# A change to a kernel

A Trainium2 kernel in raw Bass. Each change is traced through the code before it is run; then its result is given, and at the end why.

## The kernel

This version passes the check below. Parts that the changes do not touch are left out, as marked.

~~~python
from contextlib import ExitStack
import concourse.bass as bass
from concourse import mybir
F32 = mybir.dt.float32
BF16 = mybir.dt.bfloat16
I32 = mybir.dt.int32
ALU = mybir.AluOpType
ACT = mybir.ActivationFunctionType
AX = mybir.AxisListType
P = 128
B, T, C = 8, 512, 128
HEADS, DH = 16, 8
E, HID = 8, 512
MB = 2
NT = B * T // P
TB = T // P
STEPS = B // MB
MT = NT // MB
GROUPS = ((0, 2 * TB), (2 * TB, NT - 2 * TB))
EC = T // 2
HC = HID // P
G = 4
NG = HEADS // G
PARTS = 3
# ... lines 25 to 27 left out
COPIES = (PARTS, 2 * PARTS - 1)
# ... lines 29 to 32 left out
class Tokens:
    def __init__(self, eng):
        self.eng, self.counts = eng, {}
    def next(self, sem, n=1):
        key = id(sem)
        count = self.counts.get(key, (sem, 0))[1] + n
        self.counts[key] = (sem, count)
        return count
    def settle(self):
        for sem, count in self.counts.values():
            self.eng.sem_inc(sem, -count)
        self.counts = {}
def rsqrt_newton(link, dve, y, t, a, steps):
    link(dve.tensor_scalar(t.bitcast(I32), a.bitcast(I32), 1, None, ALU.logical_shift_right))
    link(dve.tensor_scalar(y.bitcast(I32), t.bitcast(I32), -1, RSQRT_SEED, ALU.mult, ALU.add))
    for _ in range(steps):
        link(dve.tensor_tensor(t, y, y, ALU.mult))
        link(dve.tensor_tensor(t, t, a, ALU.mult))
        link(dve.tensor_scalar(t, t, -0.5, 1.5, ALU.mult, ALU.add))
        link(dve.tensor_tensor(y, y, t, ALU.mult))
def row_sum(link, dve, total, s16, s8, s4, s2, src):
    add = dve.tensor_tensor
    link(dve.tensor_reduce(s16, src.rearrange("p n (k l) -> p n l k", l=16), AX.X, ALU.add))
    v = s16.rearrange("p n (a b l) -> p n a b l", a=2, b=2)
    link(add(s8, v[:, :, :, 0, :], v[:, :, :, 1, :], ALU.add))
    link(add(s4, s8[:, :, 0, :], s8[:, :, 1, :], ALU.add))
    v = s4.rearrange("p n (a b) -> p n a b", b=2)
    link(add(s2, v[:, :, :, 0], v[:, :, :, 1], ALU.add))
    link(add(total, s2[:, :, 0], s2[:, :, 1], ALU.add))
# ... lines 62 to 64 left out
def build_program(nc, ctx, x, wq, wk, wv, wattn, wnext, w1, w2, cols, rows, out):
    def sb(name, shape, dt=F32, where=ctx):
        return where.enter_context(nc.sbuf_tensor(name, shape, dt))
    def sem(name):
        return ctx.enter_context(nc.semaphore(name))
    x_tiles = x.rearrange("b (n p) c -> p (b n) c", p=P)
    out_tiles = out.rearrange("b (n p) c -> p (b n) c", p=P)
    q_dram = nc.dram_tensor("q_scratch", (B, PARTS, DH, HEADS, T), BF16, kind="Internal").ap()
    k_dram = nc.dram_tensor("k_scratch", (B, 2 * PARTS - 1, DH, HEADS, T), BF16, kind="Internal").ap()
    mask_dram = nc.dram_tensor("mask_scratch", (NT, P), BF16, kind="Internal").ap()
    x_all = sb("x_all", [P, NT, C])
    xn_all = sb("xn_all", [P, NT, C])
    gate_all = sb("gate_all", [P, NT, C])
    v_all = sb("v_all", [P, NT, HEADS * VW])
    zero_all = sb("zero_all", [P, NT])
    live_all = sb("live_all", [P, NT])
    ones_b = sb("ones_b", [PARTS, T], BF16)
    ident = sb("ident", [P, P])
    ident_b = sb("ident_b", [P, P], BF16)
# ... lines 84 to 89 stand in the diff
    assert NG * G * T == 2 * E * HID == 2 * E * HC * C
    w1_sb = w1_room[:, :].rearrange("p (e h) -> p e h", e=E)
    w2_sb = w2_room[:, :].rearrange("p (e j d) -> p e j d", e=E, j=HC)
    def stack_of(room):
        return room[:, :].bitcast(BF16).rearrange("p (g h t) -> p g h t", g=NG, h=G)
# ... lines 95 to 100 stand in the diff
        src = q_dram[bass.ds(b, 1), :, :, G * g:G * g + G, :].rearrange("b p d h t -> (b p d) (h t)")
        for r in range(PARTS):
            sp.dma_start(qx[par][PARTS * DH * r:PARTS * DH * (r + 1), g].rearrange("p h t -> p (h t)"),
                         src).then_inc(stack_in[par][g], 16)
    def load_keys(sp, b, par, g):
        for r in range(PARTS):
# ... lines 107 to 121 stand in the diff
        wq_sb, wk_sb, wv_sb = s1("wq_sb", [P, C]), s1("wk_sb", [P, C]), s1("wv_sb", [P, C])
        wattn_sb, wnext_sb = s1("wattn_sb", [P, C]), s1("wnext_sb", [P, C])
        cols_sb = s1("cols_sb", [P, cols.shape[1]])
# ... lines 125 to 127 left out
        ones_p = s1("ones_p", [P, P], BF16)
        bias_rest = s1("bias_rest", [P, 2, C])
        bias_part = s1("bias_part", [P, PARTS, 2, C], BF16)
        bias_rows = s1("bias_rows", [P, 2, C], BF16)
        s16, s8, s4 = s1("s16", [P, NT, 16]), s1("s8", [P, NT, 2, 4]), s1("s4", [P, NT, 4])
        s2 = s1("s2", [P, NT, 2])
        win = s1("win", [P, NT, 4])
        small = s1("small", [P, 16, NT])
        cen, work = xn_all, gate_all
        quo = s1("quo", [P, TB, C])
        qhi = s1("qhi", [P, TB, C])
        qlo = s1("qlo", [P, TB, C])
        xl_st = s1("xl_st", [P, 2, TB, C])
        shift = s1("shift", [P, NT])
        xnT = s1("xnT", [P, 2, T])
        xlT = s1("xlT", [P, T])
        xaT = s1("xaT", [P, T])
        hid = s1("hid", [P, 2, HC, EC])
# ... lines 146 to 154 stand in the diff
        x_in = [sem(f"x_in{k}") for k in range(len(GROUPS))]
        rows_in, bias_ready = sem("rows_in"), sem("bias_ready")
        pool_self = sem("pool_self")
        w_in, w_ffn_in = sem("w_in"), sem("w_ffn_in")
        blank, consts = sem("blank"), sem("consts")
        dve_self, act_self = sem("dve_self"), sem("act_self")
        xn_ready, sums_ready = sem("xn_ready"), sem("sums_ready")
        lanes_ready, seeds_ready = sem("lanes_ready"), sem("seeds_ready")
        xl_ready = sem("xl_ready")
        trx_done, trl_done = sem("trx_done"), sem("trl_done")
        q_done, k_done, v_done = sem("q_done"), sem("k_done"), sem("v_done")
        xa_done, h_done, eo_done, next_done = sem("xa_done"), sem("h_done"), sem("eo_done"), sem("next_done")
        w2_done = sem("w2_done")
# ... lines 168 to 176 stand in the diff
        mean, var, a, y, t, s, sh, sl, r, nr, rem, v2, y2, t2 = (small[:, k, :] for k in range(14))
        with nc.Block() as block:
            @block.sync
            def _(sp):
                for k, (t0, n) in enumerate(GROUPS):
                    sp.dma_start(x_all[:, t0:t0 + n, :], x_tiles[:, t0:t0 + n, :]).then_inc(x_in[k], 16)
                    if k == 0:
                        sp.dma_start(rows_sb[:, :, :],
                                     rows.unsqueeze(0).broadcast_to([P, 4, C])).then_inc(rows_in, 16)
                    if k == 1:
                        for dst, src in ((wq_sb, wq), (wk_sb, wk), (wattn_sb, wattn), (wv_sb, wv), (wnext_sb, wnext)):
                            sp.dma_start(dst[:, :], src).then_inc(w_in, 16)
# ... lines 189 to 192 left out
                tok = Tokens(sp)
                for i in range(B):
                    for o in range(2):
# ... lines 196 to 216 stand in the diff
                pool.memset(ident_b[:, :], 0.0).then_inc(blank, 1)
                pool.memset(causal[:, :], 0.0).then_inc(blank, 1)
                pool.memset(causalT[:, :], 0.0).then_inc(blank, 1)
# ... lines 220 to 223 left out
                for t in (ident, ident_b):
# ... lines 225 to 227 left out
                                   pattern=[[-1, P]], channel_multiplier=1).then_inc(blank, 1)
                pool.affine_select(out=causalT[:, :], in_=causalT[:, :], compare_op=ALU.is_ge, fill=-BIG, base=0,
                                   pattern=[[1, P]], channel_multiplier=-1).then_inc(blank, 1)
# ... lines 231 to 237 stand in the diff
                    ins.then_inc(pool_self, 1)
                    pool.wait_ge(pool_self, chain[0])
                pool.wait_ge(rows_in, 16)
                both = rows_sb[:, 0:2, :]
                link(pool.tensor_copy(bias_part[:, 0], both))
                link(pool.tensor_tensor(bias_rest[:, :, :], both, bias_part[:, 0], ALU.subtract))
                link(pool.tensor_copy(bias_part[:, 1], bias_rest[:, :, :]))
                link(pool.tensor_tensor(bias_part[:, 2], bias_rest[:, :, :], bias_part[:, 1], ALU.subtract))
                for p in range(PARTS):
                    on_p = slice(32 * p, 32 * p + 1)
                    link(pool.tensor_copy(bias_rows[on_p, :, :], bias_part[on_p, p]))
                pool.sem_inc(bias_ready, 1)
                tt = pool.tensor_tensor
                def second_roots(tok, group):
                    at = slice(group[0], group[0] + group[1])
                    pool.wait_ge(seeds_ready, tok.next(seeds_ready))
                    for _ in range(3):
                        link(tt(t2[:, at], y2[:, at], y2[:, at], ALU.mult))
                        link(tt(t2[:, at], t2[:, at], v2[:, at], ALU.mult))
                        link(pool.tensor_scalar(t2[:, at], t2[:, at], -0.5, 1.5, ALU.mult, ALU.add))
                        link(tt(y2[:, at], y2[:, at], t2[:, at], ALU.mult))
                def totals(tok, i):
                    at = slice(TB * i, TB * i + TB)
                    pool.wait_ge(lanes_ready, tok.next(lanes_ready))
                    v = s16[:, at, :].rearrange("p n (a b l) -> p n a b l", a=2, b=2)
                    link(tt(s8[:, at, :, :], v[:, :, :, 0, :], v[:, :, :, 1, :], ALU.add))
                    link(tt(s4[:, at, :], s8[:, at, 0, :], s8[:, at, 1, :], ALU.add))
                    v = s4[:, at, :].rearrange("p n (a b) -> p n a b", b=2)
                    link(tt(s2[:, at, :], v[:, :, :, 0], v[:, :, :, 1], ALU.add))
                    link(tt(rem[:, at], s2[:, at, 0], s2[:, at, 1], ALU.add))
                    link(pool.tensor_scalar(shift[:, at], rem[:, at], -1.0 / C, None, ALU.mult))
                    link(tt(shift[:, at], shift[:, at], y2[:, at], ALU.mult))
                    pool.sem_inc(sums_ready, 1)
                tok = Tokens(pool)
                for i in range(B):
                    if i == 0:
                        second_roots(tok, GROUPS[0])
# ... lines 275 to 280 stand in the diff
                chain = [0]
                def link(ins):
                    chain[0] += 1
# ... lines 284 to 295 stand in the diff
                                           AX.X, ALU.add))
                    link(tt(var[:, at], win[:, at, 0], win[:, at, 1], ALU.add))
                    link(tt(var[:, at], var[:, at], win[:, at, 2], ALU.add))
                    link(tt(var[:, at], var[:, at], win[:, at, 3], ALU.add))
                    link(dve.tensor_scalar(a[:, at], var[:, at], 1.0 / C, 1e-5, ALU.mult, ALU.add))
                def roots(group):
                    at = slice(group[0], group[0] + group[1])
# ... lines 303 to 306 left out
                    link(tt(sl_, s_, sh_, ALU.subtract))
                    link(tt(t_, sh_, sh_, ALU.mult))
                    link(tt(rem_, a_, t_, ALU.subtract))
                    link(tt(t_, sh_, sl_, ALU.mult))
                    link(dve.scalar_tensor_tensor(out=rem_, in0=t_, scalar=-2.0, in1=rem_, op0=ALU.mult, op1=ALU.add))
                    link(tt(t_, sl_, sl_, ALU.mult))
                    link(tt(rem_, rem_, t_, ALU.subtract))
                    link(tt(t_, rem_, y_, ALU.mult))
                    link(dve.scalar_tensor_tensor(out=s_, in0=t_, scalar=0.5, in1=s_, op0=ALU.mult, op1=ALU.add))
                    link(dve.tensor_scalar(sh_.bitcast(I32), s_.bitcast(I32), TOP12, None, ALU.bitwise_and))
                    link(tt(sl_, s_, sh_, ALU.subtract))
                    link(dve.reciprocal(r_, s_))
                    link(dve.tensor_scalar(nr_, r_, -1.0, None, ALU.mult))
                def quotients(i):
                    tiles = slice(TB * i, TB * i + TB)
                    cu, wu = cen[:, tiles, :], work[:, tiles, :]
                    link(tt(quo[:, :, :], cu, r[:, tiles].unsqueeze(2).broadcast_to([P, TB, C]), ALU.mult))
                    link(dve.tensor_scalar(qhi[:, :, :].bitcast(I32), quo[:, :, :].bitcast(I32), TOP12, None, ALU.bitwise_and))
                    link(tt(qlo[:, :, :], quo[:, :, :], qhi[:, :, :], ALU.subtract))
                    for in0, by, in1, op, dst in (
                            (qhi, sh, cu, ALU.subtract, wu), (qlo, sh, wu, ALU.add, wu),
                            (qhi, sl, wu, ALU.add, wu), (qlo, sl, wu, ALU.add, wu),
                            (wu, nr, quo, ALU.add, xn_all[:, tiles, :])):
                        for k in range(TB):
                            at = TB * i + k
                            ins = dve.scalar_tensor_tensor(out=dst[:, k, :], in0=in0[:, k, :], scalar=by[:, at:at + 1],
                                                           in1=in1[:, k, :], op0=ALU.mult, op1=op)
                        link(ins)
                    dve.sem_inc(xn_ready, 1)
                def second_seeds(group):
                    at = slice(group[0], group[0] + group[1])
                    link(dve.tensor_scalar(v2[:, at], var[:, at], 1.0 / C, None, ALU.mult))
                    link(tt(v2[:, at], v2[:, at], r[:, at], ALU.mult))
                    link(tt(v2[:, at], v2[:, at], r[:, at], ALU.mult))
                    link(dve.tensor_scalar(v2[:, at], v2[:, at], 1e-5, None, ALU.add))
                    rsqrt_newton(link, dve, y2[:, at], t2[:, at], v2[:, at], 0)
                    dve.sem_inc(seeds_ready, 1)
                def sums(i):
                    tiles = slice(TB * i, TB * i + TB)
                    dve.tensor_reduce(s16[:, tiles, :], xn_all[:, tiles, :].rearrange("p n (k l) -> p n l k", l=16),
                                      AX.X, ALU.add).then_inc(lanes_ready, 1)
                def masks():
                    dve.wait_ge(sums_ready, B)
# ... lines 350 to 373 stand in the diff
                second_seeds(GROUPS[0])
                sums(0)
# ... lines 376 to 405 stand in the diff
                        ins = act.activation(xl_st[:, i % 2, k, :], xn_all[:, TB * i + k, :], ACT.Identity,
                                             bias=shift[:, TB * i + k:TB * i + k + 1],
                                             scale=y2[:, TB * i + k:TB * i + k + 1])
                    ins.then_inc(xl_ready, 1)
                def norm_out(tok, n):
                    act.wait_ge(trx_done, tok.next(trx_done))
                    act.activation(xnT[:, n % 2, :], banks[:, TRX, :], ACT.Copy).then_inc(xnT_ready, 1)
                def second_out(tok):
                    act.wait_ge(trl_done, tok.next(trl_done))
                    act.activation(xlT[:, :], banks[:, TRL, :], ACT.Identity, bias=ln_bias,
                                   scale=ln_scale).then_inc(xlT_ready, 1)
# ... lines 417 to 431 stand in the diff
                second_out(tok)
                product_out(tok)
                for i in range(B):
                    n, last = i % STEPS, i == B - 1
                    for o, bias, done in ((0, bq, q_done), (1, bk, k_done)):
# ... lines 437 to 449 stand in the diff
                            if j % 2 == 0:
                                act.wait_ge(h_done, tok.next(h_done))
                            ins = act.activation(hid[:, h, j, :],
                                                 banks[:, bank + j // 2, EC * (j % 2):EC * (j % 2) + EC],
# ... lines 454 to 465 stand in the diff
                        ins = act.activation(eoT[:, EC * h:EC * h + EC], banks[:, XB, EC * h:EC * h + EC],
                                             ACT.Identity, bias=b2[2 * n + h])
                    ins.then_inc(eoT_ready, 1)
# ... lines 469 to 475 stand in the diff
                pe.wait_ge(w_in, 16 * 6)
                pe.wait_ge(consts, 2)
                def normed(tok, i):
                    pe.wait_ge(xn_ready, tok.next(xn_ready))
                    for k in range(TB):
                        ins = pe.transpose(banks[:, TRX, P * k:P * k + P], xn_all[:, TB * i + k, :], ident[:, :])
                    ins.then_inc(trx_done, 1)
                def second_normed(tok, i):
                    pe.wait_ge(xl_ready, tok.next(xl_ready))
                    for k in range(TB):
                        ins = pe.transpose(banks[:, TRL, P * k:P * k + P], xl_st[:, i % 2, k, :], ident[:, :])
                    ins.then_inc(trl_done, 1)
                def attn_product(tok, n):
                    pe.wait_ge(xlT_ready, tok.next(xlT_ready))
                    mm(banks[:, XB, :], wattn_sb[:, :], xlT[:, :], start=True, stop=False)
                    pe.wait_ge(xnT_ready, tok.next(xnT_ready))
                    mm(banks[:, XB, :], ident[:, :], xnT[:, n % 2, :], start=False, stop=True).then_inc(xa_done, 1)
# ... lines 493 to 496 left out
                def bias_first(row):
                    return mm(banks[:, VB, :], ones_p[:, :],
                              bias_rows[:, row:row + 1, :].broadcast_to([P, TB, C]), start=True, stop=False)
                def next_product():
                    pe.wait_ge(eoT_ready, tok.next(eoT_ready))
                    bias_first(1).then_inc(w2_done, 1)
                    for k in range(TB):
                        ins = mm(banks[:, VB, P * k:P * k + P], eoT[:, P * k:P * k + P], wnext_sb[:, :],
                                 start=False, stop=(k == TB - 1))
                    ins.then_inc(next_done, 1)
                for i in range(B):
                    n = i % STEPS
                    xT = xnT[:, n % 2, :]
                    mm(banks[:, QB, :], wq_sb[:, :], xT, start=True, stop=True).then_inc(q_done, 1)
                    mm(banks[:, KB, :], wk_sb[:, :], xT, start=True, stop=True).then_inc(k_done, 1)
                    pe.wait_ge(vb_free, tok.next(vb_free))
                    if i == 0:
                        pe.wait_ge(bias_ready, 1)
                    bias_first(0)
                    for k in range(TB):
# ... lines 517 to 522 stand in the diff
                    for h in range(2):
                        bank = H0B if h == 0 else QB
                        if h == 1:
                            pe.wait_ge(vb_free, tok.next(vb_free))
                        for j in range(HC):
                            ins = mm(banks[:, bank + j // 2, EC * (j % 2):EC * (j % 2) + EC],
                                     w1_sb[:, 2 * n + h, P * j:P * j + P], xaT[:, EC * h:EC * h + EC],
# ... lines 530 to 539 stand in the diff
                            ins = mm(banks[:, XB, EC * h:EC * h + EC], w2_sb[:, 2 * n + h, j, :],
                                     hid[:, h, j, :], start=(j == 0), stop=(j == HC - 1))
                    ins.then_inc(eo_done, 1)
                    if i < B - 1:
# ... lines 544 to 546 left out
                    if i < B - 1:
                        attn_product(tok, i + 1)
    with ExitStack() as two:
        def s2b(name, shape, dt=F32):
            return sb(name, shape, dt, two)
# ... lines 552 to 558 stand in the diff
        vg = s2b("vg", [P, NG, TB, G, VP])
        pt = s2b("pt", [P, PT0[TB]])
        mx = s2b("mx", [P, 2, G, TB])
        mneg = s2b("mneg", [P, 2, G * TB])
        mparts = s2b("mparts", [P, 2, P], BF16)
        mT = s2b("mT", [PARTS * G * TB, 2, P], BF16)
        ots = s2b("ots", [P, T])
        rec = s2b("rec", [P, TB, G, 2])
        att = s2b("att", [P, TB, C])
        res = s2b("res", [P, TB, C])
        seed = s2b("seed", [P, 2, TB])
# ... lines 570 to 580 stand in the diff
            "mparts_ready", "mt_done", "mT_ready", "misc_free"))
        st_done, exp_done, p_free = sem("st_done"), sem("exp_done"), sem("p_free")
        ot_done, ots_ready, otr_done = sem("ot_done"), sem("ots_ready"), sem("otr_done")
# ... lines 584 to 589 stand in the diff
            def _(sp):
                def maxima(tok, par, g):
                    sp.wait_ge(mT_ready, tok.next(mT_ready))
                    sp.dma_start(qx[par][MROW + 1:STACK, g].rearrange("p h (n t) -> p (h n) t", t=P),
                                 mT[:, g % 2, :]).then_inc(mrow_in[g % 2], 16)
# ... lines 595 to 601 stand in the diff
                        if g < NG - 1:
                            maxima(tok, par, g + 1)
                        elif not last:
                            maxima(tok, 1 - par, 0)
                        if not last:
                            load(b + 1, 1 - par, g)
                        if g == 3 and not first:
                            store(tok, b - 1)
                    if last:
# ... lines 611 to 615 left out
                def store(tok, b):
# ... lines 617 to 619 left out
                    sp.sem_inc(out_free, 1)
                tok = Tokens(sp)
                maxima(tok, 0, 0)
                for b in range(B):
                    batch(tok, b)
            @block.gpsimd
            def _(pool):
                pool.sem_inc(out_free, 1)
                tt = pool.tensor_tensor
                chain = [0]
                def link(ins):
                    chain[0] += 1
                    ins.then_inc(pool_self, 1)
                    pool.wait_ge(pool_self, chain[0])
                def maxima(tok, u):
                    pool.wait_ge(mx_ready, tok.next(mx_ready))
                    part = [mparts[:, u % 2, G * TB * p:G * TB * (p + 1)] for p in range(PARTS)]
                    link(pool.tensor_scalar(mneg[:, 0], mx[:, u % 2].rearrange("p h n -> p (h n)"), -1.0, None, ALU.mult))
                    link(pool.tensor_copy(part[0], mneg[:, 0]))
                    link(tt(mneg[:, 1], mneg[:, 0], part[0], ALU.subtract))
                    link(pool.tensor_copy(part[1], mneg[:, 1]))
                    tt(part[2], mneg[:, 1], part[1], ALU.subtract).then_inc(mparts_ready, 1)
                def values_in(b, g):
                    pool.tensor_copy(vg[:, g, :, :, VW * (g % 2):VW * (g % 2 + 1)],
                                     v_all[:, b * TB:b * TB + TB, G * VW * g:G * VW * (g + 1)].rearrange(
                                         "p n (h w) -> p n h w", w=VW))
                def normalise(tok):
                    var, y = seed[:, 0], seed[:, 1]
                    pool.wait_ge(stats_ready, tok.next(stats_ready))
                    for _ in range(3):
                        link(tt(newton[:, :], y, y, ALU.mult))
                        link(tt(newton[:, :], newton[:, :], var, ALU.mult))
                        link(pool.tensor_scalar(newton[:, :], newton[:, :], -0.5, 1.5, ALU.mult, ALU.add))
                        link(tt(y, y, newton[:, :], ALU.mult))
# ... lines 654 to 672 stand in the diff
                    for g in range(NG):
                        if not (last and g >= NG - 2):
                            maxima(tok, g + 2)
                        if g == 0 and not first:
                            values_in(b, NG - 1)
                        if g > 0 and not last:
                            values_in(b + 1, g - 1)
# ... lines 680 to 687 stand in the diff
                    values_in(0, g)
                link(pool.memset(mparts[:, :, :], 0.0))
                tok = Tokens(pool)
                for u in range(2):
                    maxima(tok, u)
                for b in range(B):
                    batch(tok, b)
            @block.vector
            def _(dve):
                chain = [0]
                def link(ins):
                    chain[0] += 1
                    ins.then_inc(dve_self, 1)
                    dve.wait_ge(dve_self, chain[0])
                tt = dve.tensor_tensor
                def chunk(tok, u, c):
                    q, heads = SCHUNKS[c]
                    w = P * (q + 1)
                    dve.wait_ge(s_done, tok.next(s_done))
                    ins = dve.tensor_reduce(mx[:, u % 2, heads[0]:heads[-1] + 1, q],
                                            banks[:, S0 + c % RING, 0:w * len(heads)].rearrange(
                                                "p (h k) -> p h k", k=w), AX.X, ALU.max)
                    if c + 1 < len(SCHUNKS):
                        ins.then_inc(s_free, 1)
                    else:
                        link(ins)
                        dve.sem_inc(s_free, 1)
                        dve.sem_inc(mx_ready, 1)
                def attended(tok, b, pair):
                    dve.wait_ge(otr_done, tok.next(otr_done))
                    v = banks[:, MISC, :].rearrange("p (n j w) -> p n j w", n=TB, j=G)[:, :, :, 0:VP].rearrange(
# ... lines 719 to 728 left out
                    dve.sem_inc(misc_free, 1)
                def last_rows():
# ... lines 731 to 733 left out
                    for k in range(0, TB, 2):
# ... lines 735 to 739 left out
                        link(tt(res[:, two, :], res[:, two, :], mix[:, 0, two, :], ALU.mult))
                        tt(mixed[:, two, :], res[:, two, :], mix[:, 1, two, :], ALU.add).then_inc(half_out, 1)
                def batch_stats(tok, b, piece):
                    if piece == 0:
                        dve.wait_ge(res_free, tok.next(res_free))
                        link(tt(res[:, :, :], att[:, :, :], xn_all[:, bass.ds(b * TB, TB), :], ALU.add))
# ... lines 746 to 753 left out
                    if piece == 3:
                        link(dve.tensor_scalar(seed[:, 0], aggr[:, :, 1], 1e-8, None, ALU.add))
                        rsqrt_newton(link, dve, seed[:, 1], bits[:, :], seed[:, 0], 0)
                        dve.sem_inc(stats_ready, 1)
                def batch(tok, b):
                    first, last = b == 0, b == B - 1
                    for g in range(NG):
                        for c in range(NCH):
                            if not (last and g >= NG - 2):
# ... lines 763 to 765 left out
                            if not first:
# ... lines 767 to 770 left out
                                        batch_stats(tok, b - 1, piece)
                    if last:
                        attended(tok, b, 1)
# ... lines 774 to 781 stand in the diff
                tok = Tokens(dve)
                for u in range(2):
                    for c in range(NCH):
                        chunk(tok, u, c)
                for b in range(B):
                    batch(tok, b)
            @block.scalar
            def _(act):
                def maxima(tok, u):
                    act.wait_ge(mt_done, tok.next(mt_done))
                    act.activation(mT[:, u % 2, :], banks[:, MISC, :].bitcast(BF16)[0:PARTS * G * TB, 0:P],
                                   ACT.Copy).then_inc(act_self, 1)
# ... lines 794 to 799 stand in the diff
                def weights(k, h0, nh):
                    n = T - P * k
                    return pt[:, PT0[k] + h0 * n:PT0[k] + (h0 + nh) * n]
                def batch(tok, b):
                    first, last = b == 0, b == B - 1
                    for g in range(NG):
                        for j, (k, heads) in enumerate(KCHUNKS):
# ... lines 807 to 809 left out
                            act.activation(weights(k, heads[0], len(heads)),
                                           banks[:, ST0 + j % RING, 0:(T - P * k) * len(heads)],
                                           ACT.Exp, scale=SCALE).then_inc(exp_done, 1)
                            if j == 3 and g % 2 == 0 and not (first and g == 0):
# ... lines 814 to 822 stand in the diff
                for b in range(B):
                    batch(tok, b)
            @block.tensor
            def _(pe):
                mm = pe.matmul
                def chunk(tok, par, u, c):
                    q, heads = SCHUNKS[c]
                    g, w = u % NG, P * (q + 1)
                    by = par if u < NG else 1 - par
                    pe.wait_ge(s_free, tok.next(s_free))
                    for i, h in enumerate(heads):
                        o = banks[:, S0 + c % RING, w * i:w * i + w]
                        mm(o, qx[by][0:MROW + 1, g, h, P * q:P * q + P], kx[by][0:MROW + 1, g, h, 0:w],
                           start=True, stop=False)
                        ins = mm(o[:, w - P:w], ident_b[:, :], causal[:, :], start=False, stop=True)
                    ins.then_inc(s_done, 1)
                def maxima(tok, u):
                    pe.wait_ge(mparts_ready, tok.next(mparts_ready))
                    pe.wait_ge(misc_free, tok.next(misc_free))
                    pe.transpose(banks[:, MISC, :].bitcast(BF16)[:, 0:P], mparts[:, u % 2],
                                 ident_b[:, :]).then_inc(mt_done, 1)
                def keys(tok, par, g, j):
                    k, heads = KCHUNKS[j]
                    n = T - P * k
                    pe.wait_ge(exp_done, tok.next(exp_done))
                    for i, h in enumerate(heads):
                        o = banks[:, ST0 + j % RING, n * i:n * i + n]
                        mm(o, kx[par][0:STACK, g, h, P * k:P * k + P], qx[par][0:STACK, g, h, P * k:T],
                           start=True, stop=False)
                        ins = mm(o[:, 0:P], ident_b[:, :], causalT[:, :], start=False, stop=True)
                    ins.then_inc(st_done, 1)
                def values(g, k):
                    n = T - P * k
# ... lines 856 to 866 left out
                def batch(tok, b):
                    par, first, last = b % 2, b == 0, b == B - 1
# ... lines 869 to 894 left out
                    if last:
                        pe.wait_ge(exp_done, tok.next(exp_done, RING))
# ... lines 897 to 901 left out
                for u in range(2):
                    pe.wait_ge(stack_in[0][u], tok.next(stack_in[0][u], UNIT_DMAS))
# ... lines 904 to 935 left out
~~~

## The check

Each version is built for the chip and then run in the instruction-level simulator with its race detector on. The run must end, and the outputs must be finite and agree with the reference within bounds. A version can fail by a data race, a semaphore race, a deadlock, NaN or inf, wrong values, a read of memory that it has not written, or a refusal by the build. The simulator fills memory that was never written with NaN and refuses most reads of bytes that still belong to an earlier tile.

## Change 1, to the kernel above

~~~diff
--- before.py
+++ after.py
@@ -84,6 +84,7 @@
     causal = sb("causal", [P, P], BF16)
     causalT = sb("causalT", [P, P], BF16)
     rows_sb = sb("rows_sb", [P, 4, C])
+    half = sb("half", [P, 2, C])
     STACK = MROW + 1 + PARTS
     UNIT_DMAS = 16 * (2 * PARTS + 1)
     w1_room, w2_room = sb("w1_room", [P, E * HID]), sb("w2_room", [P, E * HC * C])
@@ -95,6 +96,7 @@
     q_own, k_own = sb("q_own", [P, E * HID]), sb("k_own", [P, E * HID])
     qx, kx = [stack_of(q_own), stack_of(w1_room)], [stack_of(k_own), stack_of(w2_room)]
     stack_in = [[sem(f"stack_in{par}_{g}") for g in range(NG)] for par in range(2)]
+    mask_in = sem("first_mask_in")
     ones_in = [sem("ones_in_even"), sem("ones_in_odd")]
     banks = ctx.enter_context(nc.psum_tensor("banks", [P, 8, 512], F32))
     def load_queries(sp, b, par, g):
@@ -107,15 +109,17 @@
             src = k_dram[bass.ds(b, 1), r:r + PARTS, :, G * g:G * g + G, :].rearrange("b p d h t -> (b p d) (h t)")
             sp.dma_start(kx[par][PARTS * DH * r:PARTS * DH * (r + 1), g].rearrange("p h t -> p (h t)"),
                          src).then_inc(stack_in[par][g], 16)
-    def load_mask(sp, b, par, g):
+    def load_mask(sp, b, par, g, done):
         src = mask_dram[bass.ds(b * TB, TB), :].rearrange("n t -> (n t)")
         sp.dma_start(kx[par][MROW:MROW + 1, g],
-                     src.unsqueeze(0).unsqueeze(0).broadcast_to([1, G, T])).then_inc(stack_in[par][g], 16)
+                     src.unsqueeze(0).unsqueeze(0).broadcast_to([1, G, T])).then_inc(done, 16)
     def load_ones(sp, par):
         sp.dma_start(qx[par][MROW:MROW + 1].rearrange("p g h t -> p (g h) t"),
                      ones_b[0:1, :].unsqueeze(1).broadcast_to([1, HEADS, T])).then_inc(ones_in[par], 16)
         sp.dma_start(kx[par][MROW + 1:STACK].rearrange("p g h t -> p (g h) t"),
                      ones_b[:, :].unsqueeze(1).broadcast_to([PARTS, HEADS, T])).then_inc(ones_in[par], 16)
+    RING = 3
+    S0, ST0, OT, MISC = 0, RING, 2 * RING, 2 * RING + 1
     with ExitStack() as one:
         def s1(name, shape, dt=F32):
             return sb(name, shape, dt, one)
@@ -146,9 +150,7 @@
         eoT = s1("eoT", [P, T])
         full = s1("full", [P, 2, T])
         rest = s1("rest", [P, 2, T])
-        parts = s1("parts", [P, 2, PARTS, T], BF16)
-        gel = s1("gel", [P, T])
-        tah = s1("tah", [P, T])
+        parts = s1("parts", [P, 2, 2, PARTS, T], BF16)
         mask_b = s1("mask_b", [P, NT], BF16)
         maskT = s1("maskT", [NT, P], BF16)
         TRX, TRL, QB, KB, VB, XB, H0B = range(7)
@@ -168,9 +170,9 @@
         xnT_ready, xlT_ready = sem("xnT_ready"), sem("xlT_ready")
         split_ready, mid_ready = sem("split_ready"), sem("mid_ready")
         hid_ready, eoT_ready = sem("hid_ready"), sem("eoT_ready")
-        tah_ready, vb_free = sem("tah_ready"), sem("vb_free")
+        vb_free = sem("vb_free")
         rest_ready, low_ready = sem("rest_ready"), sem("low_ready")
-        xaT_ready, gate_done = sem("xaT_ready"), sem("gate_done")
+        xaT_ready = sem("xaT_ready")
         parts_out = [sem("q_parts_out"), sem("k_parts_out")]
         mask_ready, maskT_done, maskT_ready, mask_out = (sem(n) for n in (
             "mask_ready", "maskT_done", "maskT_ready", "mask_out"))
@@ -196,21 +198,16 @@
                         sp.wait_ge(low_ready, tok.next(low_ready))
                         for k in range(COPIES[o]):
                             dst = (q_dram, k_dram)[o][i:i + 1, k].rearrange("b d h t -> (b h) d t")
-                            sp.dma_start(dst, parts[:, o, k % PARTS, :]).then_inc(parts_out[o], 16)
+                            sp.dma_start(dst, parts[:, i % 2, o, k % PARTS, :]).then_inc(parts_out[o], 16)
                     if i == 1:
                         load_ones(sp, 0)
                     if 2 <= i < 2 + NG:
                         load_queries(sp, 0, 0, i - 2)
                         load_keys(sp, 0, 0, i - 2)
-                sp.wait_ge(maskT_ready, 1)
-                sp.dma_start(mask_dram, maskT[:, :]).then_inc(mask_out, 16)
-                sp.wait_ge(mask_out, 16)
-                for g in range(NG):
-                    load_mask(sp, 0, 0, g)
                 sp.wait_ge(w2_done, B)
                 load_ones(sp, 1)
                 for o in range(2):
-                    sp.wait_ge(parts_out[o], 16 * COPIES[o] * (B + 1))
+                    sp.wait_ge(parts_out[o], 16 * COPIES[o] * (B + 2))
             @block.gpsimd
             def _(pool):
                 pool.memset(ident[:, :], 0.0).then_inc(blank, 1)
@@ -231,7 +228,6 @@
                 pool.memset(v_all[:, :, :], 1.0).then_inc(blank, 1)
                 pool.wait_ge(blank, 12)
                 pool.sem_inc(consts, 2)
-                pool.sem_inc(gate_done, 1)
                 chain = [0]
                 def link(ins):
                     chain[0] += 1
@@ -275,6 +271,14 @@
                     if i == 2:
                         second_roots(tok, GROUPS[1])
                     totals(tok, i)
+                pool.wait_ge(maskT_ready, 1)
+                pool.dma_start(mask_dram, maskT[:, :]).then_inc(mask_out, 16)
+                pool.wait_ge(mask_out, 16)
+                for g in range(NG):
+                    load_mask(pool, 0, 0, g, mask_in)
+                pool.wait_ge(mask_in, 16 * NG)
+                for g in range(NG):
+                    pool.sem_inc(stack_in[0][g], 16)
                 pool.sem_inc(blank, -12)
             @block.vector
             def _(dve):
@@ -284,12 +288,15 @@
                     ins.then_inc(dve_self, 1)
                     dve.wait_ge(dve_self, chain[0])
                 tt = dve.tensor_tensor
+                def means(group):
+                    at = slice(group[0], group[0] + group[1])
+                    xg = x_all[:, at, :]
+                    row_sum(link, dve, mean[:, at], s16[:, at, :], s8[:, at, :, :], s4[:, at, :], s2[:, at, :], xg)
+                    link(dve.tensor_scalar(mean[:, at], mean[:, at], 1.0 / C, None, ALU.mult))
                 def variances(group):
                     t0, n = group
                     at = slice(t0, t0 + n)
                     xg = x_all[:, at, :]
-                    row_sum(link, dve, mean[:, at], s16[:, at, :], s8[:, at, :, :], s4[:, at, :], s2[:, at, :], xg)
-                    link(dve.tensor_scalar(mean[:, at], mean[:, at], 1.0 / C, None, ALU.mult))
                     link(tt(cen[:, at, :], xg, mean[:, at].unsqueeze(2).broadcast_to([P, n, C]), ALU.subtract))
                     link(tt(work[:, at, :], cen[:, at, :], cen[:, at, :], ALU.mult))
                     link(dve.tensor_reduce(win[:, at, :], work[:, at, :].rearrange("p n (w k) -> p n w k", k=32),
@@ -350,24 +357,19 @@
                     link(dve.tensor_scalar(zero_all[:, :], rem[:, :], 0.0, None, ALU.is_equal))
                     link(dve.tensor_scalar(live_all[:, :], zero_all[:, :], -1.0, 1.0, ALU.mult, ALU.add))
                     dve.tensor_scalar(mask_b[:, :], zero_all[:, :], -BIG, None, ALU.mult).then_inc(mask_ready, 1)
-                def rests(tok):
+                def rests(tok, i):
                     for o in range(2):
                         dve.wait_ge(split_ready, tok.next(split_ready))
-                        link(tt(rest[:, o, :], full[:, o, :], parts[:, o, 0, :], ALU.subtract))
+                        link(tt(rest[:, o, :], full[:, o, :], parts[:, i % 2, o, 0, :], ALU.subtract))
                         dve.sem_inc(rest_ready, 1)
-                def lows(tok):
+                def lows(tok, i):
                     for o in range(2):
                         dve.wait_ge(mid_ready, tok.next(mid_ready))
-                        link(tt(parts[:, o, 2, :], rest[:, o, :], parts[:, o, 1, :], ALU.subtract))
+                        link(tt(parts[:, i % 2, o, 2, :], rest[:, o, :], parts[:, i % 2, o, 1, :], ALU.subtract))
                         dve.sem_inc(low_ready, 1)
-                def gate(tok, i):
-                    dve.wait_ge(tah_ready, tok.next(tah_ready))
-                    link(dve.scalar_tensor_tensor(out=gate_all[:, TB * i:TB * i + TB, :].rearrange("p n c -> p (n c)"),
-                                                  in0=tah[:, :], scalar=1.0, in1=gel[:, :],
-                                                  op0=ALU.add, op1=ALU.mult))
-                    dve.sem_inc(gate_done, 1)
                 tok = Tokens(dve)
                 dve.wait_ge(x_in[0], 16)
+                means(GROUPS[0])
                 variances(GROUPS[0])
                 roots(GROUPS[0])
                 quotients(0)
@@ -376,30 +378,35 @@
                 quotients(1)
                 sums(1)
                 dve.wait_ge(x_in[1], 16)
-                rests(tok)
+                rests(tok, 0)
+                means(GROUPS[1])
+                lows(tok, 0)
                 variances(GROUPS[1])
-                lows(tok)
+                rests(tok, 1)
                 roots(GROUPS[1])
+                lows(tok, 1)
                 for i in range(2, B):
                     quotients(i)
-                    rests(tok)
+                    if i > 2:
+                        rests(tok, i - 1)
                     if i == 2:
                         second_seeds(GROUPS[1])
                     sums(i)
-                    gate(tok, i - 2)
-                    lows(tok)
+                    if i > 2:
+                        lows(tok, i - 1)
                 masks()
-                rests(tok)
-                gate(tok, B - 2)
-                lows(tok)
-                gate(tok, B - 1)
+                rests(tok, B - 1)
+                lows(tok, B - 1)
+                link(dve.memset(banks[:, OT, :], 0.0))
+                dve.wait_ge(rows_in, 16)
+                link(dve.tensor_scalar(half[:, :, :], rows_sb[:, 2:4, :], 0.5, None, ALU.mult))
             @block.scalar
             def _(act):
                 act.wait_ge(w_in, 16 * 6)
                 act.wait_ge(consts, 1)
                 act.sem_inc(vb_free, 1)
-                act.sem_inc(parts_out[0], 16 * COPIES[0])
-                act.sem_inc(parts_out[1], 16 * COPIES[1])
+                act.sem_inc(parts_out[0], 2 * 16 * COPIES[0])
+                act.sem_inc(parts_out[1], 2 * 16 * COPIES[1])
                 def second_norm(tok, i):
                     act.wait_ge(sums_ready, tok.next(sums_ready))
                     for k in range(TB):
@@ -417,15 +424,12 @@
                 def product_out(tok):
                     act.wait_ge(xa_done, tok.next(xa_done))
                     act.activation(xaT[:, :], banks[:, XB, :], ACT.Identity, bias=attn_b).then_inc(xaT_ready, 1)
-                def gelu_out(tok, last):
+                def gelu_out(tok, i):
                     act.wait_ge(next_done, tok.next(next_done))
-                    act.wait_ge(gate_done, tok.next(gate_done))
-                    act.activation(gel[:, :], banks[:, VB, :], ACT.Gelu).then_inc(act_self, 1)
-                    act.wait_ge(act_self, tok.next(act_self))
-                    act.sem_inc(vb_free, 1)
-                    if not last:
+                    act.activation(gate_all[:, TB * i:TB * i + TB, :].rearrange("p n c -> p (n c)"), banks[:, VB, :],
+                                   ACT.Gelu).then_inc(vb_free, 1)
+                    if i < B - 1:
                         product_out(tok)
-                    act.activation(tah[:, :], gel[:, :], ACT.Tanh, scale=0.5).then_inc(tah_ready, 1)
                 tok = Tokens(act)
                 norm_out(tok, 0)
                 second_norm(tok, 0)
@@ -437,13 +441,17 @@
                         act.wait_ge(done, tok.next(done))
                         act.wait_ge(parts_out[o], tok.next(parts_out[o], 16 * COPIES[o]))
                         act.activation(full[:, o, :], banks[:, QB + o, :], ACT.Relu, bias=bias)
-                        act.activation(parts[:, o, 0, :], banks[:, QB + o, :], ACT.Relu,
+                        act.activation(parts[:, i % 2, o, 0, :], banks[:, QB + o, :], ACT.Relu,
                                        bias=bias).then_inc(split_ready, 1)
                     act.wait_ge(v_done, tok.next(v_done))
                     at = slice(TB * i, TB * i + TB)
                     act.activation(v_all[:, at, :].rearrange("p n (h w) -> p n h w", w=VW)[:, :, :, 0:DH],
                                    banks[:, VB, :].rearrange("p (n h d) -> p n h d", n=TB, d=DH),
                                    ACT.Relu).then_inc(vb_free, 1)
+                    if last:
+                        act.wait_ge(maskT_done, 1)
+                        act.activation(maskT[:, :], banks[:, TRX, :].bitcast(BF16)[0:NT, 0:P],
+                                       ACT.Copy).then_inc(maskT_ready, 1)
                     for h in range(2):
                         bank = H0B if h == 0 else QB
                         for j in range(HC):
@@ -454,12 +462,8 @@
                                                  ACT.Gelu, bias=b1[2 * n + h][j])
                         ins.then_inc(hid_ready, 1)
                         act.wait_ge(rest_ready, tok.next(rest_ready))
-                        act.activation(parts[:, h, 1, :], rest[:, h, :], ACT.Copy).then_inc(mid_ready, 1)
-                    if last:
-                        act.wait_ge(maskT_done, 1)
-                        act.activation(maskT[:, :], banks[:, TRX, :].bitcast(BF16)[0:NT, 0:P],
-                                       ACT.Copy).then_inc(maskT_ready, 1)
-                    else:
+                        act.activation(parts[:, i % 2, h, 1, :], rest[:, h, :], ACT.Copy).then_inc(mid_ready, 1)
+                    if not last:
                         second_norm(tok, i + 1)
                     act.wait_ge(eo_done, tok.next(eo_done))
                     for h in range(2):
@@ -469,7 +473,7 @@
                     if not last:
                         second_out(tok)
                         norm_out(tok, i + 1)
-                    gelu_out(tok, last)
+                    gelu_out(tok, i)
             @block.tensor
             def _(pe):
                 mm = pe.matmul
@@ -517,6 +521,10 @@
                         ins = mm(banks[:, VB, P * k:P * k + P], xT[:, P * k:P * k + P], wv_sb[:, :],
                                  start=False, stop=(k == TB - 1))
                     ins.then_inc(v_done, 1)
+                    if i == B - 1:
+                        pe.wait_ge(mask_ready, 1)
+                        pe.transpose(banks[:, TRX, :].bitcast(BF16)[0:NT, 0:P], mask_b[:, :],
+                                     ident_b[:, :]).then_inc(maskT_done, 1)
                     pe.wait_ge(xaT_ready, tok.next(xaT_ready))
                     if i == 0:
                         pe.wait_ge(w_ffn_in, 32)
@@ -530,10 +538,6 @@
                                      start=True, stop=True)
                             if j % 2 == 1:
                                 ins.then_inc(h_done, 1)
-                    if i == B - 1:
-                        pe.wait_ge(mask_ready, 1)
-                        pe.transpose(banks[:, TRX, :].bitcast(BF16)[0:NT, 0:P], mask_b[:, :],
-                                     ident_b[:, :]).then_inc(maskT_done, 1)
                     for h in range(2):
                         pe.wait_ge(hid_ready, tok.next(hid_ready))
                         for j in range(HC):
@@ -552,7 +556,7 @@
         SCHUNKS = ([(3, (h,)) for h in range(G)] + [(2, (h,)) for h in range(G)]
                    + [(1, (0, 1)), (1, (2, 3)), (0, (0, 1)), (0, (2, 3))])
         KCHUNKS = [(TB - 1 - q, heads) for q, heads in SCHUNKS]
-        NCH, RING = len(SCHUNKS), 3
+        NCH = len(SCHUNKS)
         assert NCH % RING == 0
         PT0 = [sum(G * (T - P * i) for i in range(k)) for k in range(TB + 1)]
         VP = 2 * VW
@@ -570,11 +574,10 @@
         newton = s2b("newton", [P, TB])
         mix = s2b("mix", [P, 2, TB, C])
         mixed = s2b("mixed", [P, TB, C])
-        half = s2b("half", [P, 2, C])
+        gate = s2b("gate", [P, TB, C])
         stats = s2b("stats2", [P, TB, 6])
         aggr = s2b("aggr2", [P, TB, 2])
         bits = s2b("bits", [P, TB])
-        S0, ST0, OT, MISC = 0, RING, 2 * RING, 2 * RING + 1
         mrow_in = [sem("mrow_in0"), sem("mrow_in1")]
         s_done, s_free = sem("s_done"), sem("s_free")
         mparts_ready, mt_done, mT_ready, misc_free = (sem(n) for n in (
@@ -584,6 +587,7 @@
         dve_self, act_self, pool_self = sem("dve_self2"), sem("act_self2"), sem("pool_self2")
         mx_ready, stats_ready, res_free, out_ready, out_stored, out_free = (sem(n) for n in (
             "mx_ready", "stats_ready", "res_free", "out_ready", "out_stored", "out_free"))
+        tanh_ready, gate_free = sem("tanh_ready"), sem("gate_free")
         factors_ready, half_out = sem("factors_ready"), sem("half_out")
         with nc.Block() as block:
             @block.sync
@@ -595,7 +599,7 @@
                 def load(b, par, g):
                     load_queries(sp, b, par, g)
                     load_keys(sp, b, par, g)
-                    load_mask(sp, b, par, g)
+                    load_mask(sp, b, par, g, stack_in[par][g])
                 def batch(tok, b):
                     par, first, last = b % 2, b == 0, b == B - 1
                     for g in range(NG):
@@ -654,19 +658,25 @@
                     link(tt(mix[:, 0], res[:, :, :], aggr[:, :, 0:1].broadcast_to([P, TB, C]), ALU.subtract))
                     link(tt(mix[:, 1], mix[:, 0], y.unsqueeze(2).broadcast_to([P, TB, C]), ALU.mult))
                     pool.sem_inc(res_free, 1)
+                def gate_in(tok, b):
+                    gel = gate_all[:, b * TB:b * TB + TB, :]
+                    pool.wait_ge(tanh_ready, tok.next(tanh_ready))
+                    link(tt(gate[:, :, :], gate[:, :, :], gel, ALU.mult))
+                    link(tt(gate[:, :, :], gate[:, :, :], gel, ALU.add))
                 def mix_out(tok, b):
                     at = bass.ds(b * TB, TB)
                     link(tt(mix[:, 0], mix[:, 1], half[:, 0:1, :].broadcast_to([P, TB, C]), ALU.mult))
                     link(tt(mix[:, 1], mix[:, 0], half[:, 1:2, :].broadcast_to([P, TB, C]), ALU.add))
-                    link(tt(mix[:, 0], mix[:, 1], gate_all[:, at, :], ALU.mult))
+                    link(tt(mix[:, 0], mix[:, 1], gate[:, :, :], ALU.mult))
+                    pool.sem_inc(gate_free, 1)
                     pool.wait_ge(out_free, tok.next(out_free))
                     tt(mixed[:, :, :], mix[:, 0], x_all[:, at, :], ALU.add).then_inc(out_ready, 1)
                 def last_factors(tok, b):
                     at = bass.ds(b * TB, TB)
-                    link(tt(mix[:, 1], gate_all[:, at, :], half[:, 1:2, :].broadcast_to([P, TB, C]), ALU.mult))
+                    link(tt(mix[:, 1], gate[:, :, :], half[:, 1:2, :].broadcast_to([P, TB, C]), ALU.mult))
                     link(tt(mix[:, 1], mix[:, 1], x_all[:, at, :], ALU.add))
                     pool.wait_ge(out_free, tok.next(out_free))
-                    link(tt(mix[:, 0], gate_all[:, at, :], half[:, 0:1, :].broadcast_to([P, TB, C]), ALU.mult))
+                    link(tt(mix[:, 0], gate[:, :, :], half[:, 0:1, :].broadcast_to([P, TB, C]), ALU.mult))
                     pool.sem_inc(factors_ready, 1)
                 def batch(tok, b):
                     first, last = b == 0, b == B - 1
@@ -680,8 +690,10 @@
                         if g == 1 and not first:
                             normalise(tok)
                         if g == 2 and not first:
+                            gate_in(tok, b - 1)
                             mix_out(tok, b - 1)
                     if last:
+                        gate_in(tok, b)
                         last_factors(tok, b)
                 link(pool.memset(vg[:, :, :, :, :], 0.0))
                 for g in range(NG):
@@ -774,8 +786,6 @@
                         for piece in range(3):
                             batch_stats(tok, b, piece)
                         last_rows()
-                link(dve.tensor_scalar(half[:, :, :], rows_sb[:, 2:4, :], 0.5, None, ALU.mult))
-                link(dve.memset(banks[:, OT, :], 0.0))
                 dve.sem_inc(s_free, RING)
                 dve.sem_inc(res_free, 1)
                 dve.sem_inc(misc_free, 1)
@@ -794,6 +804,10 @@
                     act.wait_ge(act_self, tok.next(act_self))
                     act.sem_inc(mT_ready, 1)
                     act.sem_inc(misc_free, 1)
+                def tanh_of(tok, b):
+                    act.wait_ge(gate_free, tok.next(gate_free))
+                    act.activation(gate[:, :, :], gate_all[:, b * TB:b * TB + TB, :], ACT.Tanh,
+                                   scale=0.5).then_inc(tanh_ready, 1)
                 def output(tok):
                     act.wait_ge(ot_done, tok.next(ot_done))
                     act.activation(ots[:, :], banks[:, OT, :], ACT.Copy).then_inc(ots_ready, 1)
@@ -814,9 +828,14 @@
                                 output(tok)
                             if j == 3 and not (last and g == NG - 1):
                                 maxima(tok, g + 1)
+                            if (g, j) == (1, 9) and not first:
+                                tanh_of(tok, b - 1)
+                            if (g, j) == (3, 9) and last:
+                                tanh_of(tok, b)
                     if last:
                         output(tok)
                 act.sem_inc(exp_done, RING)
+                act.sem_inc(gate_free, 1)
                 act.sem_inc(p_free, 3)
                 tok = Tokens(act)
                 maxima(tok, 0)
~~~

### Trace

1. The diff in order.
- `half` moves from the second stack to `ctx`. `mask_in` is new. `load_mask` takes a semaphore `done`. `RING`, `S0`, `ST0`, `OT`, `MISC` move up, so `OT` = 6 and `MISC` = 7.
- `parts` becomes `[P, 2, 2, PARTS, T]`, indexed `i % 2`. `gel`, `tah`, `tah_ready` and `gate_done` go.
- SP sends `parts[:, i % 2, o, ...]`, loses the mask transfer, and ends on `B + 2`.
- GpSimd takes the mask transfer. `means` is split off `variances`. `rests` and `lows` take `i` and move. `gate` leaves the DVE, and a memset of bank 6 and `half` arrive there.
- ACT primes `parts_out` with two rounds. `gelu_out` writes `gate_all`. The mask transpose (bank TRX) and its copy move ahead of the hidden layer.
- Phase two adds `gate`, `tanh_of`, `gate_in`, `tanh_ready` and `gate_free`.

2. Space. Phase one gains 6144 B for `parts` and 1024 B for `half`, and loses 2 × 2048 B: net 3072 B per partition. Phase two gains 2048 B. The total cannot be formed, since some widths are left out, and the growth is small.

3. `gate_all` is also `work`. Could `gelu_out(i)` write tiles that the DVE still uses? `quotients(i)` links its last `wu` read before `dve.sem_inc(xn_ready, 1)`. PE takes that in `normed(i)`, then `trx_done`, `norm_out`, the products and `next_done` precede the Gelu. `variances(GROUPS[1])` writes tiles 8 to 31 before `quotients(2)`. The chain through `xn_ready` closes this.

4. `vb_free` now rides on the Gelu itself. The removed waits guarded `gel` and `tah`, which no longer exist. PE still takes one count before `bias_first(0)` and one at `h == 1`. ACT gives one at the start, one per value copy and one per Gelu. The counts match.

5. Could the new DVE order deadlock?
- Trip 0: `rests(0)` needs `split_ready` from ACT trip 0, which needs only `xn_ready` 1.
- Trip 1: `lows(1)` needs ACT's middle parts, placed before `second_norm(2)`; `sums(2)` comes after `lows(1)`.
- At DVE `i` = 7: `quotients(7)`, `rests(6)`, `sums(7)`, `lows(6)`. ACT trip 6 issues both `mid_ready` before waiting on `sums_ready` for 7.
- Then `masks()` gives `mask_ready`; PE, after the values of trip 7, transposes; ACT copies; the hidden layer follows. No cycle appears in the printed lines.

6. Is TRX free at that transpose? Its last reader is `norm_out(7)`, and PE waited on `xnT_ready` for it in `attn_product(7)`. It is free.

7. Bank 6 is `H0B` in phase one. Does `dve.memset(banks[:, OT, :], 0.0)` collide with trip 7's hidden halves? The memset follows `lows(tok, B - 1)`, which waits for both `mid_ready`. ACT issues those after the `h` = 0 Gelus that read banks 6 and 7; the Trainium skill's PSUM page gives ScalarE a strict FIFO. Those Gelus had waited on `h_done`. Later PE work writes QB, KB, XB and VB. The memset stands clear. `half` has its own `rows_in` wait.

8. Mask transfer on GpSimd. `maskT_ready` covers `maskT`; `mask_out` at 16 covers `mask_dram`; `mask_in` is waited for at 64, all four, before `pool.sem_inc(stack_in[0][g], 16)`. With 3 query and 3 key DMAs the total is 16 × 7 = `UNIT_DMAS`. Row MROW is touched by no other load. The full-count wait makes this sound.

9. Phase two `gate`. `tanh_of` waits `gate_free`: 1 primed plus 7 from `mix_out` serve 8 waits. `gate_in` waits 8 `tanh_ready`. In the last batch, (3,9) needs `mix_out(B - 2)`, and GpSimd increments `gate_free` before its `out_free` wait. That tanh therefore waits on GpSimd's `g` = 2, which needs `stats_ready`; the DVE lines placing the pieces are left out, so this is not fully closed. `tanh * gel + gel` equals the old `(tah + 1) * gel`.

10. `parts_out`. ACT waits `tok.next(parts_out[o], 16 * COPIES[o])`. Take `o` = 0, COPIES 3, 48 per trip. Primed: 96. Trip 0 waits for 48, trip 1 for 96: both are met with no DMA done. Trip 2 waits for 144, meant as "the three copies of trip 0 have left `parts[:, 0, 0]`".

11. Which increments can supply those 48? SP issues trip 0's copies after `low_ready`, then waits only for trip 1's `low_ready`, and issues trip 1's copies onto the same semaphore. Does anything make SP's second batch wait for the first? Trip 1's `low_ready` comes from `lows(1)`, after ACT's trip 1, whose wait for 96 was met by priming. So no. Can trip 1's copies be issued before ACT's wait in trip 2? `lows(1)` needs only ACT's trip 1 middle parts, and ACT still has `second_norm(2)` and the Gelu ahead. So yes. Six DMAs of 16, 96 counts, can be in flight towards a wait needing 48.

12. Does one SP queue order them? The Trainium skill's DMA page says completion is not FIFO per issuing engine, and warns that two DMAs in flight on one semaphore let the earlier wait pass early; it asks for one semaphore per in-flight slot. So 144 can be met by trip 1's increments while a trip 0 copy still reads `parts[:, 0, 0]`. Before the change, priming was 48 and trip 1 waited for 96, so trip 0's copies were complete before trip 1's could be issued; each wait had one set of increments.

13. Consequences. ACT's trip 2 write of `parts[:, 0, o, 0, :]` may overtake the read. SP's `load_queries(sp, 0, 0, 0)` at `i` = 2 has no wait of its own and leans on this same chain for `q_dram` batch 0. Trip 3 repeats the ambiguity with trips 1 and 2, and `o` = 1 likewise. The final wait, `B + 2` rounds, is a full total and is sound.

14. Weighing. Buffers, banks and mask hold up; the `tanh_of` cycle in step 9 is possible only through unseen lines. The fault met first is the `parts_out` wait of trip 2, which increments of two trips can meet; the data hazards follow from it. A detector that treats one queue's DMAs as ordered would let it through, which is the chief doubt. The forecast is a semaphore race.

Verdict before the run: it fails with a semaphore race (chance of passing: 24 in 100).

### Result

The version failed with a semaphore race.

~~~text
SemaphoreRace: Activation (I-1095) waits for semaphore $147 q_parts_out >= 144, which can be met by SP (I-64) (incremented it to 112), SP (I-65) (incremented it to 128), SP (I-66) (incremented it to 144) and also by SP (I-74) (incremented it to 160), SP (I-75) (incremented it to 176), SP (I-76) (incremented it to 192): on hardware the wait may pass after either.
~~~

## Trying a fix

Steps 10 to 12 already find this. Activation's 144 on `q_parts_out` is the 96 primed plus trip 0's 48, SP I-64 to I-66; I-74 to I-76 are trip 1's copies, which the doubled priming leaves unordered. Each slot needs its own semaphore; `k_parts_out` has the same slip.

~~~diff
--- before.py
+++ after.py
@@ -174,5 +174,5 @@
         rest_ready, low_ready = sem("rest_ready"), sem("low_ready")
         xaT_ready = sem("xaT_ready")
-        parts_out = [sem("q_parts_out"), sem("k_parts_out")]
+        parts_out = [[sem(f"q_parts_out{s}"), sem(f"k_parts_out{s}")] for s in range(2)]
         mask_ready, maskT_done, maskT_ready, mask_out = (sem(n) for n in (
             "mask_ready", "maskT_done", "maskT_ready", "mask_out"))
@@ -199,5 +199,5 @@
                         for k in range(COPIES[o]):
                             dst = (q_dram, k_dram)[o][i:i + 1, k].rearrange("b d h t -> (b h) d t")
-                            sp.dma_start(dst, parts[:, i % 2, o, k % PARTS, :]).then_inc(parts_out[o], 16)
+                            sp.dma_start(dst, parts[:, i % 2, o, k % PARTS, :]).then_inc(parts_out[i % 2][o], 16)
                     if i == 1:
                         load_ones(sp, 0)
@@ -208,5 +208,6 @@
                 load_ones(sp, 1)
                 for o in range(2):
-                    sp.wait_ge(parts_out[o], 16 * COPIES[o] * (B + 2))
+                    for s in range(2):
+                        sp.wait_ge(parts_out[s][o], 16 * COPIES[o] * (B // 2 + 1))
             @block.gpsimd
             def _(pool):
@@ -406,6 +407,7 @@
                 act.wait_ge(consts, 1)
                 act.sem_inc(vb_free, 1)
-                act.sem_inc(parts_out[0], 2 * 16 * COPIES[0])
-                act.sem_inc(parts_out[1], 2 * 16 * COPIES[1])
+                for s in range(2):
+                    for o in range(2):
+                        act.sem_inc(parts_out[s][o], 16 * COPIES[o])
                 def second_norm(tok, i):
                     act.wait_ge(sums_ready, tok.next(sums_ready))
@@ -440,5 +442,5 @@
                     for o, bias, done in ((0, bq, q_done), (1, bk, k_done)):
                         act.wait_ge(done, tok.next(done))
-                        act.wait_ge(parts_out[o], tok.next(parts_out[o], 16 * COPIES[o]))
+                        act.wait_ge(parts_out[i % 2][o], tok.next(parts_out[i % 2][o], 16 * COPIES[o]))
                         act.activation(full[:, o, :], banks[:, QB + o, :], ACT.Relu, bias=bias)
                         act.activation(parts[:, i % 2, o, 0, :], banks[:, QB + o, :], ACT.Relu,
~~~

Trip 2 now waits for 96 on slot 0's query semaphore: 48 primed and trip 0's 48. Trip 2's own copies follow that wait through `low_ready`. Each slot ends at B // 2 + 1 = 5 rounds, and the `q_dram` load at `i` = 2 stays behind trip 0. Two more semaphores are used and no more SBUF. The doubt left is a hidden fault in phase two, chiefly the `gate_free` order through left-out lines; a pass is likely. Chance of passing: 83 in 100.

The patched version passed the check.

The pass bears out that each wait on a slot's semaphore now has one set of increments to count, for q and k alike; the patched version was not run on a chip. The patch cures the fault. It keeps both slots of `parts`, so trip 1 may still store beside trip 0, and gives up only two semaphores. The doubt over `gate_free` rested on left-out lines; this run shows no fault there.

## Why change 1 failed

The rule that decides the case is in the Trainium skill's DMA page: DMAs need not complete in issue order, so two in flight on one semaphore can meet the earlier wait early, and the page asks for one semaphore per in-flight slot. Before the change, priming covered one round, so ACT's trip 1 wait held back trip 1's copies until trip 0's had landed. On a chip ACT could overwrite `parts[:, 0, 0, 0, :]` while a copy reads it, and `load_queries` could read unfinished `q_dram` (not run).

The trace in hindsight. The forecast was right, and steps 10 to 12 decided it.

Step 11's "needs only ACT's trip 1 middle parts" is too narrow: `lows(tok, 1)` also follows `rests(tok, 1)` and `roots(GROUPS[1])` on the DVE. None of these waits for a trip 0 copy, so the conclusion stands.

Step 5's "needs only `xn_ready` 1" is false: before trip 0 ACT runs `second_norm(tok, 0)`, which waits for `sums_ready`. `second_seeds(GROUPS[0])` and `sums(0)` come before `rests(tok, 0)` on the DVE, so no cycle follows and the conclusion stands.

The result settles step 14's doubt about a detector that orders one queue's DMAs. Step 13's `q_dram` read hung on the same wait; the patched version closes it with the 96 on slot 0. Step 9 rested on left-out lines; the patched version leaves that code unchanged and passes.

To carry over. When a DMA buffer gains slots and the free-count priming is raised to match, check each wait on that count. A later trip's increment that the wait did not count is safe if it is ordered after the wait or after the increments that the wait counted. If it is ordered after neither, it races, and a semaphore for each slot removes the race.
